# Attention block: group norm, QKV, softmax attention, projection, residual

A Trainium2 kernel in raw Bass, and a series of changes to it. Each change is traced through the code, then its result is given.

For each batch the kernel normalizes x by groups, forms queries, keys and values, runs attention for four head pairs, and projects with a residual. The slot tables and the 128-column head pairs fix C = 512 and T = 2304, so CH = 6, CT = 4, KT = 18, BLOCKS = 24, PJ = 24, XITEMS = 12, and a batch has 432 steps in 216 slots. ACT seeds each half of `scores` with a negated maximum, the Tensor engine adds the products, ACT takes the exponential into the `probs` ring, Pool sums the ring, and the Vector engine turns the sums into reciprocals and normalizes each block. Weight products, block sums and group statistics share `pool_bank`, whose uses are numbered by `stream_uses` and ordered by `bank_full` and `bank_free`. Every engine runs its own program in order, and semaphore counts alone order the engines against each other.

## The inputs

The reference program's inputs, by name, type and shape:

~~~text
x: float32 [4, 512, 48, 48]
L0_conv_gn_w: float32 [512]
L0_conv_gn_b: float32 [512]
L0_conv_qkv_w: float32 [1536, 512]
L0_conv_qkv_b: float32 [1536]
L0_conv_proj_w: float32 [512, 512]
L0_conv_proj_b: float32 [512]
~~~

## The kernel

This version passes the check below. Parts that the changes do not touch are left out, as marked.

~~~python
import concourse.bass as bass
from concourse import mybir
from contextlib import ExitStack
def attention_block_program(nc, x, gn_w, gn_b, wqkv_t, bqk, bv, wproj_t, bproj, att, out):
    fp32 = mybir.dt.float32
    fp32r = mybir.dt.float32r
    ALU = mybir.AluOpType
    ACT = mybir.ActivationFunctionType
    AX = mybir.AxisListType
    B, C, T = x.shape
    H = 8
    D = C // H
    CT = C // 128
    GROUP = C // 32
    EPS = 1e-5
    SCALE = float(D) ** -0.5
    PAIRS = H // 2
    N = 384
    CH = T // N
    QT = N // 128
    KT = T // 128
    STEPS = KT * CH
    BSTEPS = PAIRS * STEPS
    GS = 2
    SLOTS = STEPS // GS
    BLOCKS = PAIRS * CH
    BLOCK_SLOTS = KT // GS
    ADDS = KT - 1
    VG = KT // 3
    RING = 8
    PRIMED = 1
    PJ = CH * CT
    XPARTS = 3
    XW = T // XPARTS
    XITEMS = CT * XPARTS
    PIECES = 4
    FIN_AFTER = 2
    AHEAD = KT + 6
    UNIT_KEYS = (256, 512)
    EARLY_Q = 2
    PROBS_PRIMED = AHEAD + 1
    INNER, LAST = range(2)
    PARTS = 4
    SPREAD = (((0, 0, 2), (1, 2, 4)), ((3, 0, 1), (4, 1, 2), (5, 2, 4)), ((6, 0, 1), (7, 1, 2), (8, 2, 4)))
    LAST_OWN_Q = (((0, 0, 2), (1, 2, 4)), ((3, 0, 2), (4, 2, 4)), ((5, 0, 2), (6, 2, 4)), ((7, 0, 2), (8, 2, 4)))
    LAST_RUNS = ((13, (1, 1, 2)), (16, (1, 1, 1, 1)),
                 *((r + d, n) for r in (21, 30, 39) for d, n in ((0, (1, 1, 2)), (3, (1, 1, 2)), (6, (2, 2)))),
                 *((r, (2, 2)) for r in (48, 50, 52)))
    STATS_AT, STATS_EVERY = 44, 2
    MEAN_SLOT, VAR_SLOT, COEF_SLOT = 38, 47, 49
    NORM_AT, NORM_EVERY = 18, 2
    COEF_AT = (PAIRS - 2) * SLOTS + COEF_SLOT
    SPLIT_AT = 43
    def kind_of(p):
        return LAST if p == PAIRS - 1 else INNER
    def batch_plan(more_batches):
        before, after = ([[] for _ in range(PAIRS * SLOTS)] for _ in range(2))
        def whole(at, s, key):
            at[s].append((key, 0, PARTS))
        for p in range(PAIRS):
            s0, kind = p * SLOTS, kind_of(p)
            own_q = [("q", p, c) for c in range(EARLY_Q, CH)]
            next_k = [("k", p + 1, c) for c in range(CH)]
            next_q = [("q", p + 1, c) for c in range(EARLY_Q)]
            next_v = [("v", p + 1, g) for g in range(VG)]
            if kind == INNER:
                for n, key in enumerate(own_q + next_k + next_q + next_v):
                    for s, a, b in SPREAD[n % 3]:
                        before[s0 + n // 3 * BLOCK_SLOTS + s].append((key, a, b))
            else:
                for key, parts in zip(own_q, LAST_OWN_Q):
                    for s, a, b in parts:
                        before[s0 + s].append((key, a, b))
                if more_batches:
                    for key, (s, parts) in zip(next_k + next_q + next_v, LAST_RUNS):
                        done = 0
                        for n in parts:
                            before[s0 + s].append((key, done, done + n))
                            s, done = s + 1, done + n
            if p == PAIRS - 2 and more_batches:
                whole(before, s0 + MEAN_SLOT, ("groupmean", PAIRS, 0))
                whole(before, s0 + VAR_SLOT, ("groupvar", PAIRS, 0))
            for j in range(CH):
                if (p, j) != (PAIRS - 1, CH - 1):
                    whole(after, s0 + BLOCK_SLOTS * (j + 1) + FIN_AFTER, ("finish", p, j))
        return before, after
    def completed(items):
        return [key for key, _, b in items if b == PARTS]
    PLANS = [batch_plan(True), batch_plan(False)]
    TAIL = ("finish", PAIRS - 1, CH - 1)
    def stream_uses(plan):
        before, after = plan
        keys = [k for i in range(PAIRS * SLOTS) for k in completed(before[i] + after[i])] + [TAIL]
        return {k: n for n, k in enumerate(keys)}
    USES = [stream_uses(plan) for plan in PLANS]
    def prep_numbers(keys):
        return {k: n for n, k in enumerate(k for k in keys if k[0] in "qk")}
    PREPS = [prep_numbers(uses) for uses in USES]
    FIRST_BANKS = 5
# ... lines 100 to 110 left out
    FIRST = first_order()
    FIRST_USES = {k: (n % FIRST_BANKS, n // FIRST_BANKS)
                  for n, k in enumerate(k for k in FIRST if k[0] != "aux")}
    FIRST_PREPS = prep_numbers(FIRST_USES)
    FIRST_UNITS = [k for k in FIRST if k[0] == "aux"]
    def first_count(bank):
        return sum(1 for k, _ in FIRST_USES.values() if k == bank)
    def use(b, last, key):
        return 0, first_count(0) + len(USES[0]) * b + USES[last][key]
    def prep_number(b, last, key):
        return len(FIRST_PREPS) + len(PREPS[0]) * b + PREPS[last][key]
    def unit_at(s, last):
        u = s + AHEAD
        if last and u >= BSTEPS:
            return None
        return u // STEPS, u % STEPS // CH, u % CH
    neg_rows = nc.dram_tensor("neg_rows", (2 * QT, 128), fp32, kind="Internal").ap()
    def ends_block(unit):
        _, qt, kc = unit
        return kc == CH - 1 and qt % QT == QT - 1
    def block_of(unit):
        p, qt, _ = unit
        return p * CH + qt // QT
    with ExitStack() as ctx:
        def sb(name, shape, dt=fp32):
            return ctx.enter_context(nc.sbuf_tensor(name, shape, dt))
        def sem(name):
            return ctx.enter_context(nc.semaphore(name))
# ... lines 139 to 173 left out
        def cols(n):
            return small[:, CT * n:CT * (n + 1)]
# ... lines 176 to 178 left out
        def chunk(c):
            return slice(c * N, (c + 1) * N)
        def unit_keys(kc):
            start = kc // 2 * sum(UNIT_KEYS) + kc % 2 * UNIT_KEYS[0]
            return slice(start, start + UNIT_KEYS[kc % 2])
        def head(e):
            return slice(e * D, (e + 1) * D)
        def pair_bias(bias, p):
            return bias[:, p % PAIRS * 2:p % PAIRS * 2 + 1]
        def prob(s):
            return probs[:, s % RING * 2 * N:(s % RING + 1) * 2 * N]
        proj_sb = probs[:, 0:2 * CT * N].rearrange("p (o n) -> p o n", n=N)
        def xres(i):
            return probs[:, CT * N * (2 + i):CT * N * (3 + i)].rearrange("p (o n) -> p o n", n=N)
        def four(buf):
            return buf[:, 0:CT * N].rearrange("p (k n) -> p k n", n=N)
# ... lines 195 to 199 left out
        scores = ctx.enter_context(nc.psum_tensor("scores", [128, 2, 2, 512], fp32))
        oacc = ctx.enter_context(nc.psum_tensor("oacc", [128, 512], fp32))
        aux_banks = ctx.enter_context(nc.psum_tensor("aux_banks", [128, 2, 512], fp32))
        pool_bank = ctx.enter_context(nc.psum_tensor("pool_bank", [128, 512], fp32))
        def bank(u):
            k = u[0]
            return pool_bank[:, :] if k == 0 else scores[:, (k - 1) // 2, (k - 1) % 2, :]
# ... lines 207 to 253 left out
        stored = [sem(f"stored{i}") for i in range(2)]
        block = ctx.enter_context(nc.Block())
        def first_batch(k):
            return k == 0
        def wait_full(engine, u):
            engine.wait_ge(bank_full[u[0]], u[1] + 1)
        def wait_free(engine, u):
            engine.wait_ge(bank_free[u[0]], u[1] + 1)
        def units_done(b, s):
            return AHEAD + BSTEPS * b + s + 1
        def fin_steps(j):
            t = GS * (BLOCK_SLOTS * (j + 1) + FIN_AFTER) + GS
            return [t + i for i in range(PIECES)]
        def pieces_at():
            at = {}
            for p in range(PAIRS):
                for j in range(CH):
                    if (p, j) != (PAIRS - 1, CH - 1):
                        for i, t in enumerate(fin_steps(j)):
                            at.setdefault(p * STEPS + t, []).append((p * CH + j, i))
            return at
        PIECES_AT = pieces_at()
        def put_at():
            return {p * STEPS + fin_steps(j)[-1]: p * CH + j for p in range(PAIRS) for j in range(CH)
                    if (p, j) != (PAIRS - 1, CH - 1)}
        PUT_AT = put_at()
        LAST_S0 = (PAIRS - 1) * STEPS
        STATS_S0 = (PAIRS - 2) * STEPS
        STATS_STEPS = {STATS_S0 + STATS_AT + STATS_EVERY * n: n for n in range(XITEMS)}
        NORM_STEPS = {LAST_S0 + NORM_AT + NORM_EVERY * n: n for n in range(XITEMS)}
        @block.sync
        def _(sp):
            def load_weights(dst, p, col, signal):
                for i in range(2):
                    src = wqkv_t.rearrange("(k c) h n -> c k h n", c=128)[:, :, bass.ds(2 * p + i, 1), col:col + D]
                    sp.dma_start(dst[:, :, head(i)], src.rearrange("c k h n -> c k (h n)")).then_inc(signal, 16)
            def load_x(b, m):
                if m < XITEMS:
                    i, part = m // XPARTS, m % XPARTS
                else:
                    part, i = (m - XITEMS) // CT, (m - XITEMS) % CT
                buf = m % XPARTS
                sp.dma_start(xtile[:, buf, :], x[bass.ds(b, 1), i * 128:(i + 1) * 128, part * XW:(part + 1) * XW]
                             .rearrange("b c t -> (b c) t")).then_inc(x_in[buf], 16)
# ... lines 298 to 306 left out
                sp.dma_start(seeds[par][:, :], neg_rows.rearrange("r q -> (r q)").partition_broadcast(128))\
                  .then_inc(seeds_in[par], 16)
            def put_block(b, blk):
                p, j = blk // CH, blk % CH
                sp.wait_ge(o_normed, PRIMED + BLOCKS * b + blk + 1)
                sp.dma_start(att[p, :, chunk(j)], o_norm[:, :]).then_inc(att_out, 16)
            def stream(b, last):
                before, _ = PLANS[last]
                nb = b + 1
                for s in range(BSTEPS):
                    p, t = s // STEPS, s % STEPS
                    kind = kind_of(p)
                    if s == STATS_S0 and not last:
                        sp.wait_ge(xn_ready, XITEMS * (b + 1))
                        for m in range(XPARTS):
                            load_x(nb, m)
                    if s in STATS_STEPS and not last:
                        n = STATS_STEPS[s]
                        sp.wait_ge(stats_taken, XITEMS * (b + 1) + n + 1)
                        load_x(nb, n + XPARTS)
                    if s in NORM_STEPS and not last and NORM_STEPS[s] + XPARTS < XITEMS:
                        n = NORM_STEPS[s]
                        sp.wait_ge(xn_ready, XITEMS * (b + 1) + n + 1)
                        load_x(nb, XITEMS + n + XPARTS)
                    unit = unit_at(s, last)
                    if unit is not None and ends_block(unit):
                        blk = block_of(unit)
                        send_max(BLOCKS * b + blk, blk)
                    if s in PUT_AT:
                        blk = PUT_AT[s]
                        put_block(b, blk)
                        if blk == BLOCKS - 4:
                            sp.wait_ge(xn_ready, XITEMS * (b + 1 if last else b + 2))
                            sp.wait_ge(att_out, PRIMED + 16 * (BLOCKS * b + blk + 1))
                            load_att(b, 0)
                            load_att(b, 1)
                        elif blk == BLOCKS - 2:
                            sp.wait_ge(att_out, PRIMED + 16 * (BLOCKS * b + blk + 1))
                            load_next_att(b, 0)
                    if s % GS < GS - 1:
                        continue
                    for key in completed(before[s // GS]):
                        if key == ("q", p, CH - 1) and not (last and p == PAIRS - 1):
                            wait_full(sp, use(b, last, key))
                            load_weights(wq, (p + 1) % PAIRS, 0, wq_in)
                        elif key == ("k", p + 1, CH - 1) and not (last and p >= PAIRS - 2):
                            wait_full(sp, use(b, last, key))
                            load_weights(wk, (p + 2) % PAIRS, D, wk_in)
                        elif key == ("v", p + 1, VG - 1) and not (last and p >= PAIRS - 2):
                            wait_full(sp, use(b, last, key))
                            load_weights(wv, (p + 2) % PAIRS, 2 * D, wv_in)
            def load_att(b, tc):
                i = tc % 2
                sp.dma_start(att_raw[i], att[:, :, chunk(tc)].rearrange("k c t -> c k t")).then_inc(att_back[i], 16)
            def load_next_att(b, tc):
                sp.wait_ge(att_lo_ready, CT * (CH * b + tc + 1))
                load_att(b, tc + 2)
            def chan(ap, b, tc):
                return ap[bass.ds(b, 1), :, chunk(tc)].rearrange("b (k c) t -> c (b k) t", c=128)
            def projection(b):
                sp.wait_ge(pv_done, PRIMED + BSTEPS * (b + 1))
                sp.wait_ge(added, PRIMED + ADDS * BLOCKS * (b + 1))
                for tc in range(2):
                    sp.dma_start(xres(tc), chan(x, b, tc)).then_inc(xres_in[tc], 16)
                for tc in range(CH):
                    i = tc % 2
                    if tc == 2:
                        sp.wait_ge(att_out, PRIMED + 16 * BLOCKS * (b + 1))
                    if tc + 3 < CH:
                        load_next_att(b, tc + 1)
                    if tc == 0:
                        put_block(b, BLOCKS - 1)
                    sp.wait_ge(out_ready, PRIMED + PJ * b + CT * (tc + 1))
                    sp.dma_start(chan(out, b, tc), xres(i)).then_inc(stored[i], 16)
                    if tc + 2 < CH:
                        sp.wait_ge(stored[i], PRIMED + 16 * (CH // 2 * b + tc // 2 + 1))
                        sp.dma_start(xres(i), chan(x, b, tc + 2)).then_inc(xres_in[i], 16)
            for s in (att_out, stored[0], stored[1]):
                sp.sem_inc(s, PRIMED)
            for i in range(CT):
                sp.dma_start(xn[:, i, :], x[0, i * 128:(i + 1) * 128, :]).then_inc(x0_in[i], 16)
            load_weights(wk, 0, D, wk_in)
            load_weights(wq, 0, 0, wq_in)
# ... lines 390 to 402 left out
            def batch(b, last):
                stream(b, last)
                projection(b)
            for b in range(B):
                batch(b, b == B - 1)
            for i in range(2):
                sp.wait_ge(stored[i], PRIMED + 16 * (CH // 2) * B)
            sp.wait_ge(att_out, PRIMED + 16 * BLOCKS * B)
            for par in range(2):
                sp.wait_ge(seeds_in[par], 16 * BLOCKS // 2 * B)
            for signal in (wq_in, wk_in, wv_in):
                sp.wait_ge(signal, 32 * PAIRS * B)
        @block.tensor
        def _(pe):
            mm = nc.tensor.matmul
            def bank_for(u):
                if u[1] > 0:
                    pe.wait_ge(bank_free[u[0]], u[1])
                return bank(u)
            def filled(ins, u):
                ins.then_inc(bank_full[u[0]], 1)
            def prep(w, c, u, since=0, until=PARTS):
                to = bank(u) if since else bank_for(u)
                for k in range(CT * since // PARTS, CT * until // PARTS):
# ... lines 427 to 429 left out
                if until == PARTS:
                    filled(last, u)
            def v_group(vg, u, since=0, until=PARTS):
                to = bank(u) if since else bank_for(u)
                for n in range(3 * CT * since // PARTS, 3 * CT * until // PARTS):
# ... lines 435 to 448 left out
            def group_mean(k, u):
                pe.wait_ge(stats_done, CT * (k + 1))
                filled(mm(bank_for(u)[:, 0:CT], groups[:, :], meanvar[:, :, 0], start=True, stop=True), u)
            def group_var(k, u):
                pe.wait_ge(dev_ready, k + 1)
                filled(mm(bank_for(u)[:, 0:CT], groups[:, :], tmp, start=True, stop=True), u)
            def finish(b, blk, u):
                pe.wait_ge(added, PRIMED + ADDS * (BLOCKS * b + blk + 1))
                to = bank_for(u)
                for e in range(2):
                    last = mm(to[head(e), 0:N], ones[:, :], denom[:, blk % 2, e * N:(e + 1) * N],
                              start=True, stop=True)
                filled(last, u)
# ... lines 462 to 472 left out
            def open_banks():
                for slot in range(2):
                    for e in range(2):
                        last = mm(scores[:, slot, e, 0:N], k_hi[0][head(e), 0:128], q_hi[head(e), chunk(0)],
                                  start=True, stop=True)
                last.then_inc(banks_opened, 1)
            def make_pv(s, b, last):
                p, t = s // STEPS, s % STEPS
                kt = t % KT
                if t == 0 and p > 0:
                    wait_free(pe, use(b, last, ("v", p, VG - 1)))
                pe.wait_ge(probs_ready, PROBS_PRIMED + BSTEPS * b + s + 1)
                if kt == 0:
                    pe.wait_ge(o_saved, PRIMED + BLOCKS * b + p * CH + t // KT)
                for e in range(2):
                    ins = mm(oacc[head(e), 0:N], vals[p % 2][:, kt, head(e)],
                             prob(s)[:, e * N:(e + 1) * N], start=(kt == 0), stop=(kt == KT - 1))
                ins.then_inc(pv_done, 1)
            def unit_of_step(s, b, last):
                unit = unit_at(s, last)
                if unit is None:
                    return
                p, qt, kc = unit
                if kc == 0 and qt % QT == 0:
                    if qt == 0:
                        wait_free(pe, use(b, last, ("k", p, CH - 1)))
                    wait_free(pe, use(b, last, ("q", p, qt // QT)))
                max_unit(AHEAD + BSTEPS * b + s, p, qt, kc)
            def behind(key, since, until, b, last):
                kind, p, i = key
                u = use(b, last, key)
                pairs = PAIRS * b + p
                if kind == "q":
                    if since == 0:
                        pe.wait_ge(wq_in, 32 * (pairs + 1))
                    prep(wq, i, u, since, until)
                elif kind == "k":
                    if since == 0:
                        pe.wait_ge(wk_in, 32 * (pairs + 1))
                    if p == PAIRS and i % 2 == 0:
                        pe.wait_ge(xn_ready, XITEMS * (b + 1) + CT * (i // 2 + 1))
                    prep(wk, i, u, since, until)
                elif kind == "v":
                    if since == 0:
                        pe.wait_ge(wv_in, 32 * (pairs + 1))
                    v_group(i, u, since, until)
                elif kind == "finish":
                    finish(b, p * CH + i, u)
                elif kind == "groupmean":
                    group_mean(b + 1, u)
                else:
                    group_var(b + 1, u)
            def stream(b, last):
                before, after = PLANS[last]
                pe.wait_ge(proj_saved, PRIMED + PJ * b)
                for i in range(PAIRS * SLOTS):
                    first, second = GS * i, GS * i + 1
                    unit_of_step(first, b, last)
                    make_scores(first, b)
                    make_scores(second, b)
                    unit_of_step(second, b, last)
                    for key, since, until in before[i]:
                        behind(key, since, until, b, last)
                    if i:
                        make_pv(first - 2, b, last)
                        make_pv(first - 1, b, last)
                    for key, since, until in after[i]:
                        behind(key, since, until, b, last)
                make_pv(BSTEPS - 2, b, last)
                make_pv(BSTEPS - 1, b, last)
            def projection(b, last):
                pe.wait_ge(wproj_lo_ready, 1)
                for tc in range(CH):
                    i = tc % 2
                    if tc == 1:
                        finish(b, BLOCKS - 1, use(b, last, TAIL))
                        if not last:
                            wait_free(pe, use(b, last, ("v", PAIRS, VG - 1)))
                    for low in range(2):
                        pe.wait_ge(att_lo_ready if low else att_hi_ready, CT * (CH * b + tc + 1))
                        products = ([(wproj_hi, att_lo[i])] if low
                                    else [(wproj_hi, att_hi[i]), (wproj_lo, att_hi[i])])
                        for ot in range(CT):
                            n = tc * CT + ot
                            if not low and n >= 4:
                                pe.wait_ge(proj_saved, PRIMED + PJ * b + n - 3)
                            for w, a in products:
                                for k in range(CT):
                                    ins = mm(scores[:, n // 2 % 2, n % 2, 0:N], w[:, k, ot * 128:(ot + 1) * 128],
                                             a[:, k, :], start=(not low and w is wproj_hi and k == 0),
                                             stop=(low == 1 and k == CT - 1))
                            if low:
                                ins.then_inc(proj_full, 1)
# ... lines 566 to 568 left out
            for key in FIRST:
# ... lines 570 to 584 left out
                elif kind in ("q", "k"):
                    pe.wait_ge(wq_in if kind == "q" else wk_in, 32)
                    pe.wait_ge(xn_ready, CT * (j // 2 + 1))
                    prep(wq if kind == "q" else wk, j, u)
# ... lines 589 to 602 left out
            def batch(b, last):
                stream(b, last)
                projection(b, last)
# ... lines 606 to 608 left out
        def _(act):
            a = nc.scalar.activation
            def high_part(dst, c, bias, u):
                wait_full(act, u)
                a(dst[:, chunk(c)], bank(u)[:, 0:N], ACT.Identity, bias=bias).then_inc(hi_ready, 1)
            def v_group(dst, vg, u):
                wait_full(act, u)
                a(dst[:, 3 * vg:3 * vg + 3, :], bank(u)[:, 0:3 * 128].rearrange("p (t c) -> p t c", c=128),
                  ACT.Copy).then_inc(bank_free[u[0]], 1)
            def sqrt(u):
                wait_free(act, u)
                a(root, gvar, ACT.Sqrt).then_inc(root_ready, 1)
            def normalize(n, k):
                part, i = n // CT, n % CT
                to = xn[:, i, part * XW:(part + 1) * XW]
                tile = to
                if not first_batch(k):
                    tile = xtile[:, n % XPARTS, :]
                    act.wait_ge(x_in[n % XPARTS], 16 * (2 * CT * (k - 1) + (XITEMS + n) // XPARTS + 1))
                act.wait_ge(coefs_ready, k + 1)
                a(to, tile, ACT.Identity, scale=next_a[:, i:i + 1], bias=next_b[:, i:i + 1]).then_inc(xn_ready, 1)
            def save_o(b, blk):
                act.wait_ge(pv_done, PRIMED + BSTEPS * b + KT * (blk + 1))
                act.wait_ge(o_normed, PRIMED + BLOCKS * b + blk)
                a(o_raw[:, :], oacc[:, 0:N], ACT.Copy).then_inc(o_saved, 1)
            def att_high(b, tc, rows=slice(0, CT)):
                i = tc % 2
                act.wait_ge(att_back[i], 16 * (CH // 2 * b + tc // 2 + 1))
                a(att_hi[i][:, rows, :], att_raw[i][:, rows, :], ACT.Copy)\
                    .then_inc(att_hi_ready, rows.stop - rows.start)
            def exponentials(s, b):
                if s == 0:
                    act.wait_ge(out_ready, PRIMED + PJ * b)
                if s == RING // 2:
                    for i in range(2):
                        act.wait_ge(stored[i], PRIMED + 16 * (CH // 2) * b)
                if s >= RING:
                    gone = s - RING
                    act.wait_ge(pv_done, PRIMED + BSTEPS * b + gone + 1)
                    act.wait_ge(added, PRIMED + ADDS * (BLOCKS * b + gone // KT) + max(1, gone % KT))
                act.wait_ge(scores_full, BSTEPS * b + s + 1)
                a(prob(s).rearrange("p (h n) -> p h n", n=N), scores[:, s % 2, :, 0:N], ACT.Exp,
                  scale=SCALE).then_inc(probs_ready, 1)
            def seed(s, b, since=None):
                blk = s // KT
                if s % KT < 2:
                    act.wait_ge(seeds_in[blk % 2], 16 * (BLOCKS // 2 * b + blk // 2 + 1))
                if s < 2:
                    act.wait_ge(banks_opened, 1)
                    act.wait_ge(proj_saved, since)
                else:
                    act.wait_ge(probs_ready, PROBS_PRIMED + BSTEPS * b + s - 1)
                a(scores[:, s % 2, :, 0:N], seeds[blk % 2][:, :].rearrange("p (e n) -> p e n", n=N),
                  ACT.Copy).then_inc(seeded, 1)
            def behind(key, b, last):
                kind, p, i = key
                u = use(b, last, key)
                if kind == "q":
                    high_part(q_hi, i, pair_bias(bias_q, p), u)
                elif kind == "k":
                    high_part(k_hi[p % 2], i, pair_bias(bias_k, p), u)
                elif kind == "v":
                    v_group(vals[p % 2], i, u)
                elif kind == "groupvar":
                    sqrt(u)
            def stream(b, last):
                before, after = PLANS[last]
                for i in range(PAIRS * SLOTS):
                    for s in range(GS * i, GS * i + GS):
                        exponentials(s, b)
                    for s in range(GS * i + 2, min(GS * i + 4, BSTEPS)):
                        seed(s, b)
                    for key in completed(before[i]):
                        behind(key, b, last)
                    if i and i % BLOCK_SLOTS == 0:
                        save_o(b, i // BLOCK_SLOTS - 1)
                    for key in completed(after[i]):
                        behind(key, b, last)
                    for s in range(GS * i, GS * i + GS):
                        if s in NORM_STEPS and not last:
                            if NORM_STEPS[s] == 0:
                                wait_full(act, use(b, last, ("q", PAIRS - 1, CH - 1)))
                            normalize(NORM_STEPS[s], b + 1)
                    n = i - (PAIRS - 1) * SLOTS - SPLIT_AT
                    if 0 <= n < CT:
                        att_high(b, 0, slice(n, n + 1))
                save_o(b, BLOCKS - 1)
            def projection(b, last):
                att_high(b, 1)
                act.wait_ge(res_coefs_ready, b + 1)
                for n in range(PJ):
                    act.wait_ge(proj_full, PJ * b + n + 1)
                    if n >= 8:
                        act.wait_ge(out_ready, PRIMED + PJ * b + n - 7)
                    else:
                        act.wait_ge(added, PRIMED + ADDS * BLOCKS * (b + 1) - (RING - 1 - n // 2))
                    a(proj_sb[:, n % 8, :], scores[:, n // 2 % 2, n % 2, 0:N], ACT.Identity,
                      bias=res_b[:, n % CT:n % CT + 1]).then_inc(proj_saved, 1)
                    if n % CT == CT - 1 and n // CT + 2 < CH:
                        att_high(b, n // CT + 2)
                    if n == PJ - 3 and not last:
                        seed(0, b + 1, PRIMED + PJ * b + n + 1)
                    if n == PJ - 1 and not last:
                        seed(1, b + 1, PRIMED + PJ * b + n + 1)
# ... lines 713 to 730 left out
            def batch(b, last):
                a(warm[:, :], ones[:, 0:1], ACT.Exp)
                stream(b, last)
                projection(b, last)
# ... lines 735 to 740 left out
        def _(dve):
            v = nc.vector
            NORM_LINKS = 7
            def low_part(hi, lo, c, bias, u, n):
                dve.wait_ge(hi_ready, n + 1)
                v.scalar_tensor_tensor(lo[:, chunk(c)], bank(u)[:, 0:N], bias, hi[:, chunk(c)].bitcast(fp32),
                                       ALU.add, ALU.subtract).then_inc(bank_free[u[0]], 1)
            def unit_max(n, qt, kc, rows_negated):
                dve.wait_ge(aux_full, n + 1)
# ... lines 750 to 764 left out
            def take_stats(n, k):
# ... lines 766 to 770 left out
                else:
                    tile = xtile[:, part, :]
                    dve.wait_ge(x_in[part], 16 * (2 * CT * (k - 1) + i + 1))
                if part == 0 and (i or not first_batch(k)):
                    dve.wait_ge(stats_done, CT * k + i)
# ... lines 776 to 778 left out
                if part == XPARTS - 1:
                    dve.wait_ge(stats_taken, XPARTS * (CT * k + i + 1))
                    v.memset(spare[:, :], 0.0)
                    v.bn_aggr(meanvar[:, i, :], stats[:, :, :]).then_inc(stats_done, 1)
            def link(ins, n):
                ins.then_inc(chain, 1)
                dve.wait_ge(chain, n)
            def deviations(k, u):
                at = NORM_LINKS * k
                wait_full(dve, u)
                if not first_batch(k):
                    dve.wait_ge(coefs_ready, k)
                v.tensor_tensor(dev, meanvar[:, :, 0], bank(u)[:, 0:CT], ALU.subtract)
                v.tensor_copy(gmean, bank(u)[:, 0:CT]).then_inc(bank_free[u[0]], 1)
                wait_free(dve, u)
                link(v.tensor_tensor(inv, dev, dev, ALU.mult), at + 1)
                v.tensor_tensor(tmp, inv, meanvar[:, :, 1], ALU.add).then_inc(dev_ready, 1)
            def group_variance(u):
                wait_full(dve, u)
                v.tensor_scalar_add(gvar, bank(u)[:, 0:CT], EPS).then_inc(bank_free[u[0]], 1)
            def coefs(k):
                at = NORM_LINKS * k + 1
                dve.wait_ge(root_ready, k + 1)
                dve.wait_ge(dev_ready, k + 1)
                link(v.reciprocal(inv, root), at + 1)
                link(v.tensor_tensor(tmp, inv, inv, ALU.mult), at + 2)
                link(v.tensor_tensor(tmp, tmp, gvar, ALU.mult), at + 3)
                link(v.tensor_scalar(tmp, tmp, -0.5, 1.5, ALU.mult, ALU.add), at + 4)
                link(v.tensor_tensor(inv, inv, tmp, ALU.mult), at + 5)
                if not first_batch(k):
                    dve.wait_ge(res_coefs_ready, k)
                v.tensor_tensor(next_a, inv, gw, ALU.mult).then_inc(chain, 1)
                dve.wait_ge(chain, at + 6)
                v.tensor_tensor(tmp, gmean, next_a, ALU.mult).then_inc(shift_ready, 1)
                dve.wait_ge(shift_ready, k + 1)
                v.tensor_tensor(next_b, gb, tmp, ALU.subtract).then_inc(coefs_ready, 1)
            def take_recip(b, blk, u, piece):
                n = BLOCKS * b + blk
                if piece == 0:
                    wait_full(dve, u)
                    dve.wait_ge(cols_ready, PRIMED + n)
                    v.transpose(turned[:, :], bank(u)[:, 0:N]).then_inc(bank_free[u[0]], 1)
                elif piece == 1:
                    wait_free(dve, u)
                    dve.wait_ge(recip_ready, PRIMED + n)
                    v.reciprocal(recip_cols[:, :], turned[:, :].rearrange("p (c r) -> p c r", r=32)[:, :, 0])\
                        .then_inc(cols_ready, 1)
                elif piece == 2:
                    dve.wait_ge(cols_ready, PRIMED + n + 1)
                    dve.wait_ge(o_normed, PRIMED + n)
                    v.transpose(recip[:, :].rearrange("p (c r) -> p c r", r=32),
                                recip_cols[:, :].rearrange("p (c o) -> p c o", o=1)
                                .broadcast_to([128, N // 32, 32])).then_inc(recip_ready, 1)
                else:
                    dve.wait_ge(recip_ready, PRIMED + n + 1)
                    dve.wait_ge(o_saved, PRIMED + n + 1)
                    dve.wait_ge(att_out, PRIMED + 16 * n)
                    v.tensor_tensor(o_norm[:, :], o_raw[:, :], recip[:, :], ALU.mult).then_inc(o_normed, 1)
            def att_low(b, tc, rows=slice(0, CT)):
                i = tc % 2
                dve.wait_ge(att_hi_ready, CT * (CH * b + tc) + rows.stop)
                v.tensor_tensor(att_lo[i][:, rows, :], att_raw[i][:, rows, :], att_hi[i][:, rows, :].bitcast(fp32),
                                ALU.subtract).then_inc(att_lo_ready, rows.stop - rows.start)
            def unit_of_step(s, b, last):
                unit = unit_at(s, last)
                if unit is None:
                    return
                p, qt, kc = unit
                rows = CH * (PAIRS * b + p) + qt // QT
                unit_max(AHEAD + BSTEPS * b + s, qt, kc, rows)
                if ends_block(unit):
                    negate_max(qt // QT, units_done(b, s), rows)
            def behind(key, b, last):
                kind, p, i = key
                u = use(b, last, key)
                if kind == "q":
                    low_part(q_hi, q_lo, i, pair_bias(bias_q, p), u, prep_number(b, last, key))
                elif kind == "k":
                    low_part(k_hi[p % 2], k_lo[p % 2], i, pair_bias(bias_k, p), u,
                             prep_number(b, last, key))
                elif kind == "groupmean":
                    deviations(b + 1, u)
                elif kind == "groupvar":
                    group_variance(u)
            def low_parts(items):
                return [key for key in completed(items) if key[0] in "qk"]
            def stream(b, last):
                before, _ = PLANS[last]
                for i in range(PAIRS * SLOTS + 1):
                    for s in range(GS * i, min(GS * i + GS, BSTEPS)):
                        unit_of_step(s, b, last)
                        if s % GS == 0 and i:
                            for key in low_parts(before[i - 1]):
                                behind(key, b, last)
                        for blk, piece in PIECES_AT.get(s, ()):
                            take_recip(b, blk, use(b, last, ("finish", blk // CH, blk % CH)), piece)
                        if s in STATS_STEPS and not last:
                            take_stats(STATS_STEPS[s], b + 1)
                    if i == PAIRS * SLOTS:
                        for key in low_parts(before[i - 1]):
                            behind(key, b, last)
                    else:
                        for key in completed(before[i]):
                            if key[0] not in "qk":
                                behind(key, b, last)
                    if i == COEF_AT and not last:
                        coefs(b + 1)
                    n = i - (PAIRS - 1) * SLOTS - SPLIT_AT - 1
                    if 0 <= n < CT:
                        att_low(b, 0, slice(n, n + 1))
            def projection(b, last):
                att_low(b, 1)
                for piece in range(PIECES):
                    take_recip(b, BLOCKS - 1, use(b, last, TAIL), piece)
                for n in range(PJ):
                    tc, ot = n // CT, n % CT
                    i = tc % 2
                    if ot == 0 and 0 < tc < CH - 1:
                        att_low(b, tc + 1)
                    if ot == 0:
                        dve.wait_ge(xres_in[i], 16 * (CH // 2 * b + tc // 2 + 1))
                    dve.wait_ge(proj_saved, PRIMED + PJ * b + n + 1)
                    tile = xres(i)[:, ot, :]
                    v.scalar_tensor_tensor(tile, tile, res_a[:, ot:ot + 1], proj_sb[:, n % 8, :],
                                           ALU.mult, ALU.add).then_inc(out_ready, 1)
            for s in (o_normed, out_ready, cols_ready, recip_ready):
                dve.sem_inc(s, PRIMED)
            v.memset(ones[:, :], 1.0).then_inc(consts_made, 1)
            v.memset(neg_max[:, :], 0.0).then_inc(consts_made, 1)
            for n in range(XITEMS):
                take_stats(n, 0)
            deviations(0, FIRST_USES["groupmean", 0, 0])
            group_variance(FIRST_USES["groupvar", 0, 0])
            dve.wait_ge(consts_in, 128)
            coefs(0)
            u = FIRST_USES["bias", 0, 0]
            wait_full(dve, u)
            v.tensor_tensor(pb, pb, bank(u)[:, 0:CT], ALU.add).then_inc(bank_free[u[0]], 1)
            units = 0
            for kind, i, j in FIRST:
                u = FIRST_USES.get((kind, i, j))
                if kind == "q":
                    low_part(q_hi, q_lo, j, pair_bias(bias_q, 0), u, FIRST_PREPS[kind, i, j])
                elif kind == "k":
                    low_part(k_hi[0], k_lo[0], j, pair_bias(bias_k, 0), u, FIRST_PREPS[kind, i, j])
                elif kind == "aux":
                    unit_max(units, i, j, None)
                    units += 1
# ... lines 927 to 929 left out
            v.tensor_tensor(wproj_lo[:, :, :], wproj_full, wproj_hi[:, :, :].bitcast(fp32),
                            ALU.subtract).then_inc(wproj_lo_ready, 1)
            def batch(b, last):
                dve.wait_ge(coefs_ready, b + 1)
                dve.wait_ge(out_ready, PRIMED + PJ * b)
                dve.wait_ge(proj_saved, PRIMED + PJ * b)
                wait_free(dve, FIRST_USES["bias", 0, 0])
                v.tensor_copy(res_a, next_a)
                v.tensor_tensor(res_b, next_b, pb, ALU.add).then_inc(res_coefs_ready, 1)
                stream(b, last)
                projection(b, last)
# ... lines 941 to 943 left out
        def _(pool):
            gp = nc.gpsimd
            def add(s, b):
                kt, blk = s % KT, s // KT
                if kt == 0:
# ... lines 949 to 951 left out
                if kt == 1:
                    if blk >= 2:
                        pool.wait_ge(o_normed, PRIMED + BLOCKS * b + blk - 1)
                    gp.tensor_tensor(acc, prob(s - 1), prob(s), ALU.add).then_inc(added, 1)
                else:
                    pool.wait_ge(added, PRIMED + ADDS * (BLOCKS * b + blk) + kt - 1)
                    gp.tensor_tensor(acc, acc, prob(s), ALU.add).then_inc(added, 1)
            pool.sem_inc(added, PRIMED)
            gp.memset(groups[:, :], 1.0 / GROUP).then_inc(masks_filled, 1)
# ... lines 961 to 969 left out
            def batch(b):
                pool.wait_ge(o_normed, PRIMED + BLOCKS * b)
                for s in range(BSTEPS):
                    add(s, b)
            for b in range(B):
                batch(b)
def kernel(**inputs):
# ... lines 977 to 981 left out
    B, C, HH, WW = x.shape
    H, CT = 8, C // 128
    D = C // H
    bqkv = np.asarray(inputs["L0_conv_qkv_b"]).reshape(H, 3 * D)
    def columns(v):
        return np.ascontiguousarray(np.asarray(v).reshape(CT, 128).T)
# ... lines 988 to 999 left out
    aps = {n: nc.dram_tensor(n, v.shape, mybir.dt.from_np(v.dtype), kind="ExternalInput").ap()
           for n, v in arrays.items()}
    att = nc.dram_tensor("att", (CT, 128, HH * WW), fp32, kind="Internal").ap()
    out = nc.dram_tensor("out", (B, C, HH * WW), fp32, kind="ExternalOutput").ap()
# ... lines 1004 to 1007 left out
~~~

## The check

Each version is built for the chip and then run in the instruction-level simulator with its race detector on. The run must end, and the outputs must be finite and agree with the reference within bounds. A version can fail by a data race (a PSUM bank conflict among them), a semaphore race, a deadlock, NaN or inf, wrong values, a read of memory that it has not written, or a refusal by the build. The simulator fills memory that was never written with NaN and refuses most reads of bytes that still belong to an earlier tile.

## Change 1, to the kernel above

~~~diff
--- before.py
+++ after.py
@@ -524,7 +524,6 @@
                     group_var(b + 1, u)
             def stream(b, last):
                 before, after = PLANS[last]
-                pe.wait_ge(proj_saved, PRIMED + PJ * b)
                 for i in range(PAIRS * SLOTS):
                     first, second = GS * i, GS * i + 1
                     unit_of_step(first, b, last)
@@ -544,7 +543,7 @@
                 pe.wait_ge(wproj_lo_ready, 1)
                 for tc in range(CH):
                     i = tc % 2
-                    if tc == 1:
+                    if tc == 2:
                         finish(b, BLOCKS - 1, use(b, last, TAIL))
                         if not last:
                             wait_free(pe, use(b, last, ("v", PAIRS, VG - 1)))
~~~

The change drops the Tensor engine's `proj_saved` wait at the head of `stream` and moves its closing `finish` and `wait_free` in `projection` from `tc == 1` to `tc == 2`. Two things are to be checked: whether `make_scores` still overwrites `scores` only after the previous projection's reads, and whether the Tensor engine reaches `finish` without needing anything that follows `take_recip` on the Vector engine.

At n = 20 and 21 ACT's `projection` makes its last reads of half 0 of `scores`, at n = 22 and 23 of half 1, and each adds one to `proj_saved`. The seed of half 0 waits for 1 + 24b + 22, the seed of half 1 for 1 + 24(b + 1). The dropped wait asked for that same last count, so it could not place a matmul behind the second seed. `seed` signals only `seeded`, and the race detector accepts the kernel above, so `make_scores` follows its seed and with it the reads.

Before `tc == 2` the Tensor engine waits for `att_hi_ready` and `att_lo_ready` up to 4(6b + 2) and for `proj_saved` up to 1 + 24b + 4, at n = 7. `att_low(b, 0)` runs in the Vector `stream`, and `att_low(b, 1)` precedes the `take_recip` loop. ACT's n = 0 to 3 await no `out_ready`, which `if n >= 8` keeps for later. `finish` therefore starts while the Vector engine waits at piece 0.

Verdict: it passes the check.

Result: the version passed the check.

## Change 2, to the kernel above

This one passes the check and is taken as given; some later changes start from it.

~~~diff
--- before.py
+++ after.py
@@ -43,13 +43,16 @@
     PARTS = 4
     SPREAD = (((0, 0, 2), (1, 2, 4)), ((3, 0, 1), (4, 1, 2), (5, 2, 4)), ((6, 0, 1), (7, 1, 2), (8, 2, 4)))
     LAST_OWN_Q = (((0, 0, 2), (1, 2, 4)), ((3, 0, 2), (4, 2, 4)), ((5, 0, 2), (6, 2, 4)), ((7, 0, 2), (8, 2, 4)))
+    FINAL_OWN_Q = (((0, 0, 2), (1, 2, 4)), ((4, 0, 1), (6, 1, 2), (8, 2, 3), (10, 3, 4)),
+                   ((12, 0, 1), (14, 1, 2), (16, 2, 3), (18, 3, 4)), ((21, 0, 1), (23, 1, 2), (25, 2, 3), (27, 3, 4)))
     LAST_RUNS = ((13, (1, 1, 2)), (16, (1, 1, 1, 1)),
                  *((r + d, n) for r in (21, 30, 39) for d, n in ((0, (1, 1, 2)), (3, (1, 1, 2)), (6, (2, 2)))),
                  *((r, (2, 2)) for r in (48, 50, 52)))
-    STATS_AT, STATS_EVERY = 44, 2
-    MEAN_SLOT, VAR_SLOT, COEF_SLOT = 38, 47, 49
+    STATS_AT, STATS_EVERY = 30, 2
+    MEAN_SLOT, VAR_SLOT, COEF_SLOT = 29, 38, 41
+    COEF_PARTS = 8
     NORM_AT, NORM_EVERY = 18, 2
-    COEF_AT = (PAIRS - 2) * SLOTS + COEF_SLOT
+    COEF_SLOTS = [(PAIRS - 2) * SLOTS + COEF_SLOT + n for n in range(COEF_PARTS)]
     SPLIT_AT = 43
     def kind_of(p):
         return LAST if p == PAIRS - 1 else INNER
@@ -68,7 +71,7 @@
                     for s, a, b in SPREAD[n % 3]:
                         before[s0 + n // 3 * BLOCK_SLOTS + s].append((key, a, b))
             else:
-                for key, parts in zip(own_q, LAST_OWN_Q):
+                for key, parts in zip(own_q, LAST_OWN_Q if more_batches else FINAL_OWN_Q):
                     for s, a, b in parts:
                         before[s0 + s].append((key, a, b))
                 if more_batches:
@@ -263,7 +266,7 @@
             return AHEAD + BSTEPS * b + s + 1
         def fin_steps(j):
             t = GS * (BLOCK_SLOTS * (j + 1) + FIN_AFTER) + GS
-            return [t + i for i in range(PIECES)]
+            return [t, t + 1, t + 2, t + 4]
         def pieces_at():
             at = {}
             for p in range(PAIRS):
@@ -374,7 +377,7 @@
                         sp.wait_ge(att_out, PRIMED + 16 * BLOCKS * (b + 1))
                     if tc + 3 < CH:
                         load_next_att(b, tc + 1)
-                    if tc == 0:
+                    if tc == 1:
                         put_block(b, BLOCKS - 1)
                     sp.wait_ge(out_ready, PRIMED + PJ * b + CT * (tc + 1))
                     sp.dma_start(chan(out, b, tc), xres(i)).then_inc(stored[i], 16)
@@ -544,7 +547,7 @@
                 pe.wait_ge(wproj_lo_ready, 1)
                 for tc in range(CH):
                     i = tc % 2
-                    if tc == 1:
+                    if tc == 2:
                         finish(b, BLOCKS - 1, use(b, last, TAIL))
                         if not last:
                             wait_free(pe, use(b, last, ("v", PAIRS, VG - 1)))
@@ -796,22 +799,31 @@
             def group_variance(u):
                 wait_full(dve, u)
                 v.tensor_scalar_add(gvar, bank(u)[:, 0:CT], EPS).then_inc(bank_free[u[0]], 1)
-            def coefs(k):
+            def coefs(k, part):
                 at = NORM_LINKS * k + 1
-                dve.wait_ge(root_ready, k + 1)
-                dve.wait_ge(dev_ready, k + 1)
-                link(v.reciprocal(inv, root), at + 1)
-                link(v.tensor_tensor(tmp, inv, inv, ALU.mult), at + 2)
-                link(v.tensor_tensor(tmp, tmp, gvar, ALU.mult), at + 3)
-                link(v.tensor_scalar(tmp, tmp, -0.5, 1.5, ALU.mult, ALU.add), at + 4)
-                link(v.tensor_tensor(inv, inv, tmp, ALU.mult), at + 5)
-                if not first_batch(k):
-                    dve.wait_ge(res_coefs_ready, k)
-                v.tensor_tensor(next_a, inv, gw, ALU.mult).then_inc(chain, 1)
-                dve.wait_ge(chain, at + 6)
-                v.tensor_tensor(tmp, gmean, next_a, ALU.mult).then_inc(shift_ready, 1)
-                dve.wait_ge(shift_ready, k + 1)
-                v.tensor_tensor(next_b, gb, tmp, ALU.subtract).then_inc(coefs_ready, 1)
+                if 0 < part < COEF_PARTS - 1:
+                    dve.wait_ge(chain, at + part)
+                if part == 0:
+                    dve.wait_ge(root_ready, k + 1)
+                    dve.wait_ge(dev_ready, k + 1)
+                    v.reciprocal(inv, root).then_inc(chain, 1)
+                elif part == 1:
+                    v.tensor_tensor(tmp, inv, inv, ALU.mult).then_inc(chain, 1)
+                elif part == 2:
+                    v.tensor_tensor(tmp, tmp, gvar, ALU.mult).then_inc(chain, 1)
+                elif part == 3:
+                    v.tensor_scalar(tmp, tmp, -0.5, 1.5, ALU.mult, ALU.add).then_inc(chain, 1)
+                elif part == 4:
+                    v.tensor_tensor(inv, inv, tmp, ALU.mult).then_inc(chain, 1)
+                elif part == 5:
+                    if not first_batch(k):
+                        dve.wait_ge(res_coefs_ready, k)
+                    v.tensor_tensor(next_a, inv, gw, ALU.mult).then_inc(chain, 1)
+                elif part == 6:
+                    v.tensor_tensor(tmp, gmean, next_a, ALU.mult).then_inc(shift_ready, 1)
+                else:
+                    dve.wait_ge(shift_ready, k + 1)
+                    v.tensor_tensor(next_b, gb, tmp, ALU.subtract).then_inc(coefs_ready, 1)
             def take_recip(b, blk, u, piece):
                 n = BLOCKS * b + blk
                 if piece == 0:
@@ -881,18 +893,19 @@
                         for key in completed(before[i]):
                             if key[0] not in "qk":
                                 behind(key, b, last)
-                    if i == COEF_AT and not last:
-                        coefs(b + 1)
+                    if i in COEF_SLOTS and not last:
+                        coefs(b + 1, COEF_SLOTS.index(i))
                     n = i - (PAIRS - 1) * SLOTS - SPLIT_AT - 1
                     if 0 <= n < CT:
                         att_low(b, 0, slice(n, n + 1))
             def projection(b, last):
                 att_low(b, 1)
-                for piece in range(PIECES):
-                    take_recip(b, BLOCKS - 1, use(b, last, TAIL), piece)
                 for n in range(PJ):
                     tc, ot = n // CT, n % CT
                     i = tc % 2
+                    if (tc, ot) == (2, 0):
+                        for piece in range(PIECES):
+                            take_recip(b, BLOCKS - 1, use(b, last, TAIL), piece)
                     if ot == 0 and 0 < tc < CH - 1:
                         att_low(b, tc + 1)
                     if ot == 0:
@@ -910,7 +923,8 @@
             deviations(0, FIRST_USES["groupmean", 0, 0])
             group_variance(FIRST_USES["groupvar", 0, 0])
             dve.wait_ge(consts_in, 128)
-            coefs(0)
+            for part in range(COEF_PARTS):
+                coefs(0, part)
             u = FIRST_USES["bias", 0, 0]
             wait_full(dve, u)
             v.tensor_tensor(pb, pb, bank(u)[:, 0:CT], ALU.add).then_inc(bank_free[u[0]], 1)
~~~

## Change 3, on top of change 2

~~~diff
--- before.py
+++ after.py
@@ -60,6 +60,8 @@
         before, after = ([[] for _ in range(PAIRS * SLOTS)] for _ in range(2))
         def whole(at, s, key):
             at[s].append((key, 0, PARTS))
+        def part(s, key, since, until):
+            (before if since else after)[s].append((key, since, until))
         for p in range(PAIRS):
             s0, kind = p * SLOTS, kind_of(p)
             own_q = [("q", p, c) for c in range(EARLY_Q, CH)]
@@ -69,16 +71,16 @@
             if kind == INNER:
                 for n, key in enumerate(own_q + next_k + next_q + next_v):
                     for s, a, b in SPREAD[n % 3]:
-                        before[s0 + n // 3 * BLOCK_SLOTS + s].append((key, a, b))
+                        part(s0 + n // 3 * BLOCK_SLOTS + s, key, a, b)
             else:
                 for key, parts in zip(own_q, LAST_OWN_Q if more_batches else FINAL_OWN_Q):
                     for s, a, b in parts:
-                        before[s0 + s].append((key, a, b))
+                        part(s0 + s, key, a, b)
                 if more_batches:
                     for key, (s, parts) in zip(next_k + next_q + next_v, LAST_RUNS):
                         done = 0
                         for n in parts:
-                            before[s0 + s].append((key, done, done + n))
+                            part(s0 + s, key, done, done + n)
                             s, done = s + 1, done + n
             if p == PAIRS - 2 and more_batches:
                 whole(before, s0 + MEAN_SLOT, ("groupmean", PAIRS, 0))
@@ -527,7 +529,6 @@
                     group_var(b + 1, u)
             def stream(b, last):
                 before, after = PLANS[last]
-                pe.wait_ge(proj_saved, PRIMED + PJ * b)
                 for i in range(PAIRS * SLOTS):
                     first, second = GS * i, GS * i + 1
                     unit_of_step(first, b, last)
~~~

The change lists each projection's first piece in `after` instead of `before`, and drops the Tensor engine's `proj_saved` wait at the head of `stream`. Two things are to be checked: whether `pool_bank` is still taken in the order that `stream_uses` numbers, with no other use between a key's pieces, and whether `make_scores` writes `scores` only after the previous projection's reads.

Every entry of the tables has at least two pieces, so a completing piece has `since` above 0 and stays in `before`. `completed(before[i] + after[i])` lists the same keys in the same order, and the numbers of `stream_uses` stand. An inner pair's keys hold slots 0 to 1, 3 to 5 and 6 to 8 of each nine; `finish` and the group keys fall on remainder 2. In the last pair `LAST_OWN_Q` ends at slot 8, `LAST_RUNS` leaves 20, 29, 38 and 47 free, and `FINAL_OWN_Q` holds 0 to 1, 4 to 10, 12 to 18 and 21 to 27 against `finish` at 2, 11, 20 and 29. No use falls between pieces, and each `bank_for` awaits uses already issued.

ACT seeds half 0 after `proj_saved` counts n = 21, its last read there, and half 1 after n = 23. The dropped wait asked for that final count too, so it could not order a matmul behind the second seed. `seed` signals only `seeded`, and the race detector accepts the kernel above: `make_scores` follows its seed and so the reads.

Verdict: it passes the check.

Result: the version passed the check.

## Change 4, on top of change 2

~~~diff
--- before.py
+++ after.py
@@ -71,7 +71,7 @@
                     for s, a, b in SPREAD[n % 3]:
                         before[s0 + n // 3 * BLOCK_SLOTS + s].append((key, a, b))
             else:
-                for key, parts in zip(own_q, LAST_OWN_Q if more_batches else FINAL_OWN_Q):
+                for key, parts in zip(own_q, LAST_OWN_Q):
                     for s, a, b in parts:
                         before[s0 + s].append((key, a, b))
                 if more_batches:
@@ -266,7 +266,7 @@
             return AHEAD + BSTEPS * b + s + 1
         def fin_steps(j):
             t = GS * (BLOCK_SLOTS * (j + 1) + FIN_AFTER) + GS
-            return [t, t + 1, t + 2, t + 4]
+            return [t + i for i in range(PIECES)]
         def pieces_at():
             at = {}
             for p in range(PAIRS):
@@ -527,7 +527,6 @@
                     group_var(b + 1, u)
             def stream(b, last):
                 before, after = PLANS[last]
-                pe.wait_ge(proj_saved, PRIMED + PJ * b)
                 for i in range(PAIRS * SLOTS):
                     first, second = GS * i, GS * i + 1
                     unit_of_step(first, b, last)
~~~

The change uses `LAST_OWN_Q` in every batch, returns `fin_steps` to consecutive steps, and drops the Tensor engine's `proj_saved` wait at the head of `stream`. Two things are to be checked: whether the last batch's query pieces occupy `pool_bank` with no `finish` between them, and whether `make_scores` writes `scores` only after the previous projection's reads.

In the last pair, counted from its first slot, `LAST_OWN_Q` puts the four queries at slots 0 to 1, 3 to 4, 5 to 6 and 7 to 8. `finish` of the preceding pair's last block lies in `after` of slot 2, and the pair's own first `finish` in slot 11. In the last plan 54 weight keys and 17 blocks come earlier, so `("q", 3, 2)` has number 71, that `finish` 72 and `("q", 3, 3)` 73, the order in which the Tensor engine issues them. No `finish` stands between two pieces. `fin_steps` keeps piece 0 at t and ends at t + 3, and `PUT_AT` follows it.

The previous projection reads half 0 of `scores` last at n = 21 and half 1 at n = 23. ACT seeds half 0 after `proj_saved` has counted 22 of the 24, half 1 after all 24. The dropped wait asked for all 24 too, so it could not order a matmul behind the second seed. `seed` signals only `seeded`, and the race detector accepts the kernel above, so `make_scores` follows its seed and the reads.

Verdict: it passes the check.

Result: the version passed the check.

## Change 5, to the kernel above

~~~diff
--- before.py
+++ after.py
@@ -888,8 +888,6 @@
                         att_low(b, 0, slice(n, n + 1))
             def projection(b, last):
                 att_low(b, 1)
-                for piece in range(PIECES):
-                    take_recip(b, BLOCKS - 1, use(b, last, TAIL), piece)
                 for n in range(PJ):
                     tc, ot = n // CT, n % CT
                     i = tc % 2
~~~

The change removes from the Vector engine's `projection` the loop that calls `take_recip` on the last block of a batch. Two things are to be checked: whether `o_normed` still reaches the count that `put_block(b, BLOCKS - 1)` awaits, and whether `bank_free` for `pool_bank` still counts the use that `finish` fills for `TAIL`.

`o_normed` starts at `PRIMED`, 1, and rises only in piece 3 of `take_recip`. `PIECES_AT` skips the last block of a batch, so batch 0 raises it 23 times, to 24. `put_block(b, BLOCKS - 1)` waits for `PRIMED + BLOCKS * b + blk + 1`, which is 25. The next increment belongs to batch 1's `stream`, behind the Vector engine's `projection` of batch 0.

That `projection` handles n = 0 to 7 on the first `xres` loads. At n = 8 it waits for `xres_in[0]` at 16 * (0 + 1 + 1) = 32. The second load of `xres(0)` stands in the sync engine's `tc == 0` trip, after `put_block`. The sync engine waits for the Vector engine at 24 of 25, the Vector engine for the sync engine at 16 of 32, and neither moves.

`finish` still fills the `TAIL` use of `pool_bank`, and nothing now frees it, so batch 1's first `prep` would find `bank_free` one short. That `prep` comes after the whole `projection`, so the circle over `o_normed` is met first.

Verdict: it deadlocks.

Result: the version deadlocked.

~~~text
DeadlockException: Deadlock detected!
simulate(): machine quiescent with 5 timeline(s) still parked — deadlock:
  Core 0: SP waits for DVE, DVE waits for SP.
  Core 0: SP is stuck at I-421 (DMACopy, kernel.py:312): o_normed (Sem152) is 24 and must be >= 25. DVE I-44034 (TensorTensor, kernel.py:836) would add 1, but comes 71 instructions after I-43907, where DVE is stuck; 68 more instructions would add to it.
  Core 0: DVE is stuck at I-43907 (EventSemaphore, just before kernel.py:900): xres_in0 (Sem158) is 16 and must be >= 32. SP I-425 (DMACopy, kernel.py:383) would add 16, but comes 2 instructions after I-421, where SP is stuck; 10 more instructions would add to it.
[cut]
~~~

## Change 6, on top of change 2

~~~diff
--- before.py
+++ after.py
@@ -43,7 +43,7 @@
     PARTS = 4
     SPREAD = (((0, 0, 2), (1, 2, 4)), ((3, 0, 1), (4, 1, 2), (5, 2, 4)), ((6, 0, 1), (7, 1, 2), (8, 2, 4)))
     LAST_OWN_Q = (((0, 0, 2), (1, 2, 4)), ((3, 0, 2), (4, 2, 4)), ((5, 0, 2), (6, 2, 4)), ((7, 0, 2), (8, 2, 4)))
-    FINAL_OWN_Q = (((0, 0, 2), (1, 2, 4)), ((4, 0, 1), (6, 1, 2), (8, 2, 3), (10, 3, 4)),
+    FINAL_OWN_Q = (((0, 0, 1), (1, 1, 2), (3, 2, 3), (4, 3, 4)), ((5, 0, 1), (6, 1, 2), (7, 2, 3), (8, 3, 4)),
                    ((12, 0, 1), (14, 1, 2), (16, 2, 3), (18, 3, 4)), ((21, 0, 1), (23, 1, 2), (25, 2, 3), (27, 3, 4)))
     LAST_RUNS = ((13, (1, 1, 2)), (16, (1, 1, 1, 1)),
                  *((r + d, n) for r in (21, 30, 39) for d, n in ((0, (1, 1, 2)), (3, (1, 1, 2)), (6, (2, 2)))),
@@ -527,7 +527,6 @@
                     group_var(b + 1, u)
             def stream(b, last):
                 before, after = PLANS[last]
-                pe.wait_ge(proj_saved, PRIMED + PJ * b)
                 for i in range(PAIRS * SLOTS):
                     first, second = GS * i, GS * i + 1
                     unit_of_step(first, b, last)
~~~

The change respaces the pieces of the first two entries of `FINAL_OWN_Q` and drops the Tensor engine's `proj_saved` wait at the head of `stream`. Two things are to be checked: whether `make_scores` writes `scores` only after the previous projection's reads, and whether each query's pieces hold `pool_bank` in the order numbered by `stream_uses`, with no `finish` between them.

ACT seeds half 0 of `scores` after `proj_saved` counts n = 21 and half 1 after n = 23, the last reads of each. The dropped wait asked for the latter count and so could not order a matmul behind the second seed; `seed` signals only `seeded`, and the race detector accepts the kernel above, so `make_scores` still follows the reads.

In the final batch's last pair `("q", 3, 2)` now has pieces at slots 0, 1, 3 and 4, while `("finish", 2, 5)` lies in `after` of slot 2. `stream_uses` numbers by completion: 54 weight keys and 17 blocks come earlier, so that `finish` is 71 and the query 72.

At slot 0 `since` is 0, so `prep` calls `bank_for(u)` and waits for `bank_free[u[0]]` to include use 71. Piece 0 of `take_recip` frees use 71, after `wait_full`. Its `bank_full` comes from `finish`, which the Tensor engine issues two slots after the wait where it stands. It waits for itself. That `finish` would also overwrite the half-built sum, but slot 0 comes first.

Verdict: it deadlocks.

Result: the version deadlocked.

~~~text
DeadlockException: Deadlock detected!
simulate(): machine quiescent with 45 timeline(s) still parked — deadlock:
  core 0 I-1367: parked on SemWait { wait: SyncWait { sync_type: semaphore, id: 152, ant_name: Some("o_normed"), wait_mode: sem_ge_imm, wait_value: Some(91), wait_reg: None }, receive_overhead_ns: 0 }
  core 0 I-28614: parked on DeviceAcquire { device: Engine { engine: PE, component: WAIT_STAGE }, role: OTHER, parts: DeviceParts { mask: 65535, mode: 0 } }
  core 0 I-28614: parked on SemWait { wait: SyncWait { sync_type: semaphore, id: 130, ant_name: Some("bank_free0"), wait_mode: sem_ge_imm, wait_value: Some(370), wait_reg: None }, receive_overhead_ns: 29 }
  core 0 I-28615: parked on DeviceAcquire { device: Engine { engine: PE, component: WAIT_STAGE }, role: OTHER, parts: DeviceParts { mask: 65535, mode: 0 } }
[cut]
~~~

## Change 7, to the kernel above

~~~diff
--- before.py
+++ after.py
@@ -524,7 +524,6 @@
                     group_var(b + 1, u)
             def stream(b, last):
                 before, after = PLANS[last]
-                pe.wait_ge(proj_saved, PRIMED + PJ * b)
                 for i in range(PAIRS * SLOTS):
                     first, second = GS * i, GS * i + 1
                     unit_of_step(first, b, last)
~~~

The change removes the Tensor engine's wait on `proj_saved` at the head of `stream`, so that a batch's first instructions are held only by their own waits. Two things are to be checked: whether `make_scores` writes each half of `scores` only after the previous projection's reads of it, and whether the first `prep` writes `pool_bank` only after `take_recip` has read the `TAIL` use.

ACT's `projection` reads half 0 of `scores` last at n = 20 and 21 and half 1 at n = 22 and 23, each with `.then_inc(proj_saved, 1)`. The Trainium skill's PSUM page says that such an increment fires at completion. The seed of half 0 awaits 1 + 24b + 22 and the seed of half 1 awaits 1 + 24(b + 1), so each follows its half's reads. The removed wait asked for the second count as well and could not order a matmul behind that seed. `seed` signals only `seeded`, and the race detector accepts the kernel above, so `make_scores` is held by its seed.

The first key that a batch completes is `("q", 0, 2)`, number 0, so its use is one above the preceding batch's `TAIL`. At `since` 0 `prep` calls `bank_for(u)`, which waits for `bank_free[u[0]]` to reach that number, with every earlier use freed. For `TAIL` the increment sits on piece 0's `v.transpose(turned[:, :], bank(u)[:, 0:N])`, the only read of that use. The write follows it.

Verdict: it passes the check.

Result: the version passed the check.
